# A change to a kernel

A Trainium2 kernel in raw Bass. Each change is traced through the code before it is run; then its result is given, and at the end why.

## The inputs

From the reference program:

~~~python
kernel_name = 'mk_conv_attn_hybrid_d2_conv_nhwc768_r4_b21587'
~~~

The reference program's inputs, by name, type and shape:

~~~text
x: float32 [16, 16, 16, 192]
L0_conv_W1: float32 [48, 192]
L0_conv_b1: float32 [48]
L0_conv_W2: float32 [192, 48]
L0_conv_b2: float32 [192]
L1_attn_Wq: float32 [192, 192]
L1_attn_bq: float32 [192]
L1_attn_Wk: float32 [192, 16]
L1_attn_bk: float32 [16]
L1_attn_Wv: float32 [192, 16]
L1_attn_bv: float32 [16]
L1_ffn_gate_w: float32 [8, 192]
L1_ffn_gate_bank: float32 [8, 192, 384]
L1_ffn_up_bank: float32 [8, 192, 384]
L1_ffn_down_bank: float32 [8, 384, 192]
~~~

## The kernel

This version passes the check below. Parts that the changes do not touch are left out, as marked.

~~~python
from contextlib import ExitStack
import concourse.bass as bass
from concourse import mybir
F32 = mybir.dt.float32
F32R = mybir.dt.float32r
I32 = mybir.dt.int32
U32 = mybir.dt.uint32
ALU = mybir.AluOpType
ACT = mybir.ActivationFunctionType
AX = mybir.AxisListType
P = 128
IMAGES, SIDE, C = 16, 16, 192
SEQ = SIDE * SIDE
TOKENS = IMAGES * SEQ
DH = 48
DP = 64
CB = C - P
HEADS, HD = 12, 16
QW = C + 3 * HD
KC, VC = C, C + 2 * HD
EXPERTS, HID = 8, 384
TILES = TOKENS // P
QT = 4
QUADS = TILES // QT
# ... lines 25 to 31 stand in the diff
EPS = 1e-5
SCALE = HD ** -0.5
def quad(i, s):
    return RING * i + s
def made(n):
    return n + 1 + RING
def freed(n):
    return n + 1
def bcast(ap, axis, n):
    v = ap.unsqueeze(axis)
    shape = list(v.shape)
# ... lines 43 to 52 stand in the diff
            return whole.enter_context(nc.sbuf_tensor(name, shape, dt))
        wa_hi = keep("wa_hi", [P, EXPERTS, 2 * HID], F32R)
        wa_lo = keep("wa_lo", [P, EXPERTS, 2 * HID], F32R)
        wb_hi = keep("wb_hi", [P, EXPERTS, 2 * HID], F32R)
        wb_lo = keep("wb_lo", [CB, EXPERTS, 2 * HID], F32R)
# ... lines 58 to 76 stand in the diff
    def sb(self, name, shape, dt=F32):
        return self.stack.enter_context(self.nc.sbuf_tensor(f"{self.phase}_{name}", shape, dt))
    def ps(self, name, shape):
        return self.stack.enter_context(self.nc.psum_tensor(f"{self.phase}_{name}", shape, F32))
    def sem(self, name):
        return self.stack.enter_context(self.nc.semaphore(f"{self.phase}_{name}"))
def conv_phase(nc, xs, mean, rstd, x_tiles, xT, w1, w2, lowpass, wgu, wa_hi, wa_lo, ytab, eye, ident):
    with ExitStack() as stack:
        a = Scope(nc, stack, "conv")
        w1a, w1b = a.sb("w1a", [P, DH]), a.sb("w1b", [CB + 1, DH])
        w2s = a.sb("w2s", [P, C])
# ... lines 88 to 94 stand in the diff
        stats, mv = a.sb("stats", [P, RING, QT, 6]), a.sb("mv", [P, RING, QT, 2])
        vtmp, half = a.sb("vtmp", [P, RING, QT]), a.sb("half", [P, 1])
        ps_w1, ps_f = a.ps("ps_w1", [P, RING, 512]), a.ps("ps_f", [P, RING, 512])
# ... lines 98 to 104 stand in the diff
        w1_done, fft_done, w2_done = a.sem("w1_done"), a.sem("fft_done"), a.sem("w2_done")
        gelu_done, abs_done, hi_done = a.sem("gelu_done"), a.sem("abs_done"), a.sem("hi_done")
        added, stats_done, mv_done = a.sem("added"), a.sem("stats_done"), a.sem("mv_done")
# ... lines 108 to 110 left out
        with nc.Block() as block:
            @block.sync
            def _(sp):
                sp.dma_start(w1a[:], w1[0:P, :]).then_inc(consts_in, 16)
                sp.dma_start(w1b[:], w1[P:C + 1, :]).then_inc(consts_in, 16)
                def load(i, s):
                    q = quad(i, s)
# ... lines 118 to 125 stand in the diff
                    sp.dma_start(stage[:, s], wgu[0:P, q, :]).then_inc(stage_in[s], 16)
                load(0, 0)
                sp.dma_start(lp[:], lowpass.rearrange("(h p) s -> p h s", p=P)).then_inc(consts_in, 16)
                sp.dma_start(w2s[0:DH + 1, :], w2).then_inc(consts_in, 16)
# ... lines 130 to 137 stand in the diff
                        load(i, s)
                        load_weights(i, s)
            @block.tensor
            def _(pe):
# ... lines 142 to 147 left out
                def in_product(i, s):
                    q = quad(i, s)
                    pe.wait_ge(xt_in[s], 32 * i + 32)
                    pe.wait_ge(gelu_done, freed(q))
                    for t in range(QT):
                        at = ps_w1[:, s, t * DH:(t + 1) * DH]
                        nc.tensor.matmul(at, xta[:, s, bass.ts(t, P)], w1a[:], start=True, stop=False)
                        last = nc.tensor.matmul(at, xtb[:, s, bass.ts(t, P)], w1b[:], start=False, stop=True)
                    last.then_inc(w1_done, 1)
                def lowpass_product(i, s):
                    q = quad(i, s)
                    pe.wait_ge(gelu_done, made(q))
                    pe.wait_ge(abs_done, freed(q))
                    for h in range(2):
                        last = nc.tensor.matmul(ps_f[:, s, 0:SEQ], g[:, s, h].rearrange("p m d -> p (m d)"),
                                                lp[:, h, :], start=(h == 0), stop=(h == 1))
                    last.then_inc(fft_done, 1)
                def out_product(i, s):
                    q = quad(i, s)
                    pe.wait_ge(abs_done, made(q))
                    pe.wait_ge(added, freed(q))
                    for m in range(2):
                        k = slice(DP * m, DP * m + DH + 1)
                        for h in range(2):
                            last = nc.tensor.matmul(ps_c[:, s, m, h * C:(h + 1) * C], yt[k, s, bass.ts(h, P)],
                                                    w2s[k, :], start=True, stop=True)
                    last.then_inc(w2_done, 1)
# ... lines 175 to 184 left out
                last = QUADS // RING - 1
# ... lines 186 to 189 left out
            def _(act):
# ... lines 191 to 195 left out
                def gelu(i, s):
                    q = quad(i, s)
                    act.wait_ge(w1_done, made(q))
                    act.wait_ge(fft_done, freed(q))
# ... lines 200 to 202 left out
                def magnitude(i, s):
                    q = quad(i, s)
                    act.wait_ge(fft_done, made(q))
                    act.wait_ge(w2_done, freed(q))
                    nc.scalar.activation(yt[:, s, :], ps_f[:, s, 0:SEQ], ACT.Abs,
                                         bias=y_bias[:, 0:1]).then_inc(abs_done, 1)
                def split(i, s):
                    act.wait_ge(stage_in[s], 16 * i + 16)
                    nc.scalar.activation(wa_hi[:, quad(i, s), :], stage[:, s], ACT.Copy).then_inc(hi_done, 1)
# ... lines 212 to 222 left out
                last = QUADS // RING - 1
# ... lines 224 to 226 left out
            def _(pool):
# ... lines 228 to 234 left out
                def split(i, s):
# ... lines 236 to 238 left out
                    nc.gpsimd.tensor_tensor(wa_lo[:, q, :], stage[:, s], wa_hi[:, q, :].bitcast(F32),
                                            ALU.subtract).then_inc(lo_done, 1)
# ... lines 241 to 249 left out
                last = QUADS // RING - 1
                split(last, 1)
                deviation(last, 0)
                deviation(last, 1)
            @block.vector
            def _(dve):
                nc.vector.memset(xtb[CB:CB + 1, :, :], 1.0).then_inc(bias_row, 1)
                dve.sem_inc(added, RING)
                dve.sem_inc(stats_done, RING)
# ... lines 259 to 273 stand in the diff
def row_statistics(nc, dve, q, s, xs, stats, mv, written, stats_done, mv_done, pow_done, mean_done, dve_turn):
    dve.wait_ge(written, made(q))
    dve.sem_inc(dve_turn, 1)
    for t in range(QT):
        ins = nc.vector.bn_stats(stats[:, s, t, :], xs[:, QT * q + t, :])
    ins.then_inc(stats_done, 1)
    dve.wait_ge(stats_done, made(q))
    dve.wait_ge(pow_done, freed(q))
    dve.wait_ge(mean_done, freed(q))
# ... lines 283 to 286 left out
def row_deviation(nc, pool, q, s, mv, vtmp, half, mean, rstd, mv_done, eps_done, pow_done, mean_done, pool_turn):
    pool.wait_ge(mv_done, made(q))
    pool.sem_inc(pool_turn, 1)
    nc.gpsimd.tensor_scalar(vtmp[:, s, :], mv[:, s, :, 1], EPS, None, ALU.add).then_inc(eps_done, 1)
    nc.gpsimd.tensor_copy(mean[:, bass.ts(q, QT)], mv[:, s, :, 0]).then_inc(mean_done, 1)
# ... lines 292 to 295 left out
def normalise(nc, dve, q, s, xs, mean, rstd, xn, tr_done, xn_done):
    dve.wait_ge(tr_done, freed(q))
    for t in range(QT):
        at = QT * q + t
        ins = nc.vector.tensor_scalar(xn[:, s, t, :], xs[:, at, :], mean[:, bass.ds(at, 1)],
                                      rstd[:, bass.ds(at, 1)], ALU.subtract, ALU.mult)
    ins.then_inc(xn_done, 1)
def transposes(nc, pe, q, s, xn, eye, ps_a, ps_b, xn_done, ev_done, tr_done):
    pe.wait_ge(xn_done, made(q))
    pe.wait_ge(ev_done, freed(q))
    for t in range(QT):
        nc.tensor.transpose(ps_a[:, s, bass.ts(t, P)], xn[:, s, t, 0:P], eye[:])
        ins = nc.tensor.transpose(ps_b[0:CB, s, bass.ts(t, P)], xn[:, s, t, P:C], eye[:])
    ins.then_inc(tr_done, 1)
def evacuate(nc, act, q, s, ps_a, ps_b, xa, xb, tr_done, used, ev_done):
    act.wait_ge(tr_done, made(q))
# ... lines 312 to 318 stand in the diff
        cos_t, sin_t = a.sb("cos_t", [P, QT, 24]), a.sb("sin_t", [P, QT, 24])
        xn = a.sb("xn", [P, RING, QT, C])
# ... lines 321 to 332 left out
        zero = a.sb("zero", [P, ROW])
        ps_a, ps_b = a.ps("ps_a", [P, RING, 512]), a.ps("ps_b", [P, RING, 512])
        ps_q = a.ps("ps_q", [P, RING, 2, 512])
        consts_in, stored, filled, bias_row = a.sem("consts_in"), a.sem("stored"), a.sem("filled"), a.sem("bias_row")
# ... lines 337 to 342 left out
        pv_done, res_done = a.sem("pv_done"), a.sem("res_done")
# ... lines 344 to 346 left out
        last = QUADS // RING - 1
        with nc.Block() as block:
            @block.sync
            def _(sp):
                sp.dma_start(wqa[:], wqkv[0:P, :]).then_inc(consts_in, 16)
                sp.dma_start(wqb[:], wqkv[P:C + 1, :]).then_inc(consts_in, 16)
                for h in range(2):
# ... lines 354 to 379 stand in the diff
                pe.sem_inc(qkv_done, RING)
                pe.wait_ge(consts_in, 6 * 16)
                pe.wait_ge(bias_row, 1)
                def turn(i, s):
                    transposes(nc, pe, quad(i, s), s, xn, eye, ps_a, ps_b, xn_done, ev_done, tr_done)
                def project(i, s):
                    q = quad(i, s)
                    pe.wait_ge(ev_done, made(q))
                    pe.wait_ge(cp_done, freed(q))
                    for t in range(QT):
                        at = ps_q[:, s, t // 2, (t % 2) * QW:(t % 2 + 1) * QW]
                        nc.tensor.matmul(at, xa[:, s, bass.ts(t, P)], wqa[:], start=True, stop=False)
                        ins = nc.tensor.matmul(at, xb[:, s, bass.ts(t, P)], wqb[:], start=False, stop=True)
# ... lines 393 to 404 stand in the diff
                act.sem_inc(ev_done, RING)
                act.sem_inc(cp_done, RING)
                act.sem_inc(ex_done, RING)
                act.sem_inc(hi_done, RING)
                def out_of_psum(i, s):
                    evacuate(nc, act, quad(i, s), s, ps_a, ps_b, xa, xb, tr_done, qkv_done, ev_done)
                def copy_qkv(i, s):
                    q = quad(i, s)
                    act.wait_ge(qkv_done, made(q))
                    act.wait_ge(prod_done, freed(q))
                    act.wait_ge(pv_done, freed(q))
                    for h in range(2):
                        ins = nc.scalar.activation(qkv[:, s, 2 * h:2 * h + 2, :],
                                                   ps_q[:, s, h, 0:2 * QW].rearrange("p (t c) -> p t c", t=2), ACT.Copy)
                    ins.then_inc(cp_done, 1)
                def exponential(i, s):
                    q = quad(i, s)
                    act.wait_ge(diff_done, made(q))
                    nc.scalar.activation(ex[:, s], diff[:, s], ACT.Exp, scale=SCALE).then_inc(ex_done, 1)
                def split(i, s):
# ... lines 425 to 433 stand in the diff
                with act.Fori(0, last) as i:
                    quad_work(i, 0, True)
                    quad_work(i, 1, True)
                quad_work(last, 0, True)
                quad_work(last, 1, False)
            @block.gpsimd
            def _(pool):
                for c in (lo_done, pow_done, eps_done, mean_done, kk_done, pv_done):
                    pool.sem_inc(c, RING)
                nc.gpsimd.memset(zero[:], 0.0).then_inc(filled, 1)
# ... lines 444 to 446 left out
                def rotate_key(i, s):
                    q = quad(i, s)
                    pool.wait_ge(cp_done, made(q))
                    pool.wait_ge(prod_done, freed(q))
                    pool.sem_inc(pool_turn, 1)
                    nc.gpsimd.tensor_tensor(ka[:], qkv[:, s, :, KC:KC + 24], cos_t[:], ALU.mult)
                    nc.gpsimd.tensor_tensor(kb[:], qkv[:, s, :, KC + 8:KC + 32], sin_t[:], ALU.mult).then_inc(rope_step, 1)
                    pool.wait_ge(rope_step, 3 * q + 1)
                    nc.gpsimd.tensor_tensor(kr[:], ka[:], kb[:], ALU.add).then_inc(rope_step, 1)
                    pool.wait_ge(rope_step, 3 * q + 2)
                    nc.gpsimd.tensor_tensor(kc[:], kr[:, :, 0:HD], cos_t[:, :, 0:HD], ALU.mult)
                    nc.gpsimd.tensor_tensor(kd[:], kr[:, :, 8:8 + HD], sin_t[:, :, 0:HD], ALU.mult).then_inc(rope_step, 1)
                    pool.wait_ge(rope_step, 3 * q + 3)
                    nc.gpsimd.tensor_tensor(kk[:, s], kc[:], kd[:], ALU.subtract).then_inc(kk_done, 1)
                def split(i, s):
# ... lines 462 to 464 left out
                    nc.gpsimd.tensor_tensor(wb_lo[:, q, :], stage[0:CB, s], wb_hi[0:CB, q, :].bitcast(F32),
                                            ALU.subtract).then_inc(lo_done, 1)
                def weigh_value(i, s):
                    q = quad(i, s)
                    pool.wait_ge(wt_done, made(q))
                    pool.wait_ge(res_done, freed(q))
                    pool.sem_inc(pool_turn, 1)
                    w = wt[:, s].rearrange("p (t h) -> p t h", t=QT)
                    for h in range(2):
                        t = slice(2 * h, 2 * h + 2)
                        ins = nc.gpsimd.tensor_tensor(pv[:, s, t], bcast(w[:, t, :], 3, HD),
# ... lines 476 to 495 left out
            def _(dve):
# ... lines 497 to 502 left out
                def scores(i, s):
                    q = quad(i, s)
                    dve.wait_ge(kk_done, made(q))
                    for h in range(2):
                        t = slice(2 * h, 2 * h + 2)
                        ins = nc.vector.tensor_tensor(
# ... lines 509 to 512 left out
                    nc.vector.tensor_reduce(score[:, s], prod[:].rearrange("p t h d -> p (t h) d"), AX.X,
                                            ALU.add).then_inc(score_done, 1)
                    dve.wait_ge(score_done, made(q))
                    nc.vector.tensor_tensor(diff[:, s], score[:, s], score[:, s], ALU.subtract).then_inc(diff_done, 1)
                def weights(i, s):
                    q = quad(i, s)
                    dve.wait_ge(ex_done, made(q))
                    nc.vector.tensor_scalar(den[:, s], ex[:, s], float(HEADS), None, ALU.mult).then_inc(den_done, 1)
# ... lines 521 to 523 left out
                    dve.wait_ge(pv_done, freed(q))
                    nc.vector.tensor_tensor(wt[:, s], den[:, s], rec[:, s], ALU.mult).then_inc(wt_done, 1)
                def residual(i, s):
                    q = quad(i, s)
                    dve.wait_ge(pv_done, made(q))
                    at = xs[:, bass.ts(q, QT), :]
                    nc.vector.tensor_tensor(at, at, pv[:, s].rearrange("p t h d -> p t (h d)"),
                                            ALU.add).then_inc(res_done, 1)
# ... lines 532 to 543 left out
                residual(last, 0)
                weights(last, 1)
                residual(last, 1)
def routing_phase(nc, xs, mean, rstd, eye, gate, tri, iotas, row_tiles, down, wd_hi, wd_lo,
                  idx_map, tile_col, tile_exp):
    E, T = EXPERTS, TILES
    with ExitStack() as stack:
        a = Scope(nc, stack, "route")
        ga, gb = a.sb("ga", [P, E]), a.sb("gb", [CB, E])
        trit = a.sb("trit", [P, P])
        ones = a.sb("ones", [P, P])
        io = a.sb("io", [P, MAPW])
# ... lines 556 to 564 stand in the diff
        lg, pr, tmp, m1, m2, tmp2 = (a.sb(n, [P, T, E]) for n in ("lg", "pr", "tmp", "m1", "m2", "tmp2"))
        both, gates, base = a.sb("both", [P, T, E]), a.sb("gates", [P, T, E]), a.sb("base", [P, T, E])
        tot, inc = a.sb("tot", [P, E, T]), a.sb("inc", [P, E, T])
# ... lines 568 to 579 stand in the diff
        ps_t, ps_m = a.ps("ps_t", [P, 512]), a.ps("ps_m", [P, 512])
        consts_in, gates_out = a.sem("consts_in"), a.sem("gates_out")
# ... lines 582 to 587 left out
        chosen, counted = a.sem("chosen"), a.sem("counted")
        gates_done = a.sem("gates_done")
        hot_done, map_done = a.sem("hot_done"), a.sem("map_done")
        last = QUADS // RING - 1
        consts = [(ga, gate[0:P, :]), (gb, gate[P:C, :]), (trit, tri)] + [
            (dst, src) for dst, src in zip((io, desc, off, first, idp, step, pad), iotas)]
        with nc.Block() as block:
            @block.sync
            def _(sp):
                for s in range(RING):
                    sp.sem_inc(rows_out[s], 32)
                for dst, src in consts:
                    sp.dma_start(dst[:], src).then_inc(consts_in, 16)
                def load_weights(i, s):
                    q = quad(i, s)
                    sp.wait_ge(lo_done, freed(q))
                    sp.dma_start(stage[:, s].rearrange("p (k c) -> p k c", k=3),
                                 down[q].rearrange("(k p) c -> p k c", p=P)).then_inc(stage_in[s], 16)
                def store(i, s):
                    q = quad(i, s)
                    sp.wait_ge(xn_done, made(q))
                    sp.dma_start(row_tiles[:, bass.ts(q, QT), 0:C], xn[:, s]).then_inc(rows_out[s], 16)
                    sp.dma_start(row_tiles[:, bass.ts(q, QT), C:GC], xn[:, s, :, P:C]).then_inc(rows_out[s], 16)
# ... lines 611 to 616 left out
                for s in range(RING):
                    sp.wait_ge(rows_out[s], 32 * (QUADS // RING + 1))
                sp.wait_ge(gates_out, 16)
            @block.gpsimd
            def _(pool):
                pool.sem_inc(lo_done, RING)
                nc.gpsimd.memset(ones[:], 1.0).then_inc(filled, 1)
                def split(i, s):
# ... lines 625 to 627 left out
                    nc.gpsimd.tensor_tensor(wd_lo[:, q, :], stage[:, s], wd_hi[:, q, :].bitcast(F32),
                                            ALU.subtract).then_inc(lo_done, 1)
# ... lines 630 to 633 left out
            def _(act):
                act.sem_inc(ev_done, RING)
                act.sem_inc(hi_done, RING)
                with act.Fori(0, QUADS // RING) as i:
                    for s in range(RING):
# ... lines 639 to 641 left out
                        nc.scalar.activation(wd_hi[:, q, :], stage[:, s], ACT.Copy).then_inc(hi_done, 1)
# ... lines 643 to 645 left out
            def _(pe):
# ... lines 647 to 651 left out
                def gate_product(i, s):
                    q = quad(i, s)
                    pe.wait_ge(ev_done, made(q))
                    for t in range(QT):
                        at = ps_g[:, bass.ds((QT * q + t) * E, E)]
# ... lines 657 to 672 left out
                nc.tensor.matmul(ps_t[:, 0:T * E], ones[:], flat, start=True, stop=True).then_inc(counted, 1)
# ... lines 674 to 685 left out
            def _(dve):
# ... lines 687 to 694 left out
                def then(ins):
                    ins.then_inc(chain, 1)
                    count[0] += 1
                    dve.wait_ge(chain, count[0])
                tt2, ts = nc.vector.tensor_tensor, nc.vector.tensor_scalar
                def reduce(dst, src, op):
                    then(nc.vector.tensor_reduce(dst, src, AX.X, op))
# ... lines 702 to 704 left out
                dve.wait_ge(gate_done, QUADS + RING)
# ... lines 706 to 708 left out
                tt2(lg[:], logits, over(mx), ALU.subtract).then_inc(diff_done, 1)
# ... lines 710 to 725 left out
                tt2(both[:], m1[:], m2[:], ALU.add).then_inc(chosen, 1)
# ... lines 727 to 733 left out
                tt2(gates[:], tmp[:], tmp2[:], ALU.add).then_inc(gates_done, 1)
# ... lines 735 to 739 left out
                then(tt2(tot[:], inc[:], tot[:], ALU.subtract))
                then(tt2(base[:], ps_p[:, 0:T * E].rearrange("p (t e) -> p t e", e=E), off[:], ALU.add))
                then(tt2(base[:], base[:], tot[:].rearrange("p e t -> p t e"), ALU.add))
                tt2(tmp[:], m1[:], base[:], ALU.mult)
                then(tt2(tmp2[:], m2[:], base[:], ALU.mult))
                nc.vector.tensor_reduce(pos[:, 0, :], tmp[:], AX.X, ALU.add)
                reduce(pos[:, 1, :], tmp2[:], ALU.add)
                then(nc.vector.tensor_copy(posi[:], pos[:]))
                ts(keyi[:, 0], posi[:], 7, None, ALU.arith_shift_right)
                then(ts(keyi[:, 1], posi[:], P - 1, None, ALU.bitwise_and))
                then(nc.vector.tensor_copy(keyb[:], keyi[:]))
                def hot(n, t, k, ring):
# ... lines 752 to 758 stand in the diff
                with dve.Fori(1, T) as t:
# ... lines 760 to 767 stand in the diff
                then(tt2(gc[:], ge[:], bcast(ce[:], 1, TILES_MAX), ALU.mult))
                e_j, start_j, a_j, b_j, c_j, d_j, v_j, w_j = (tt[:, k, :] for k in range(8))
                nc.vector.tensor_reduce(e_j, ge[:], AX.X, ALU.add)
                reduce(start_j, gc[:], ALU.add)
                ts(v_j, e_j, float(E), None, ALU.is_lt)
                then(tt2(a_j, J, start_j, ALU.subtract))
                then(nc.vector.scalar_tensor_tensor(out=b_j, in0=e_j, scalar=float(SLOTS), in1=a_j,
                                                    op0=ALU.mult, op1=ALU.add))
                then(ts(c_j, b_j, -float(MAPW), None, ALU.add))
                then(tt2(d_j, c_j, v_j, ALU.mult))
                ts(tile_col[:], d_j, float(MAPW), None, ALU.add)
# ... lines 779 to 802 stand in the diff
        silu_done, hid_done = a.sem("silu_done"), a.sem("hid_done")
        h_hi_done, h_lo_done, y_done = a.sem("h_hi_done"), a.sem("h_lo_done"), a.sem("y_done")
        N = TILES_MAX
        with nc.Block() as block:
            @block.gpsimd
            def _(pool):
                pool.sem_inc(idx_done, RING)
# ... lines 810 to 849 stand in the diff
                    pe.sem_inc(c, RING)
                def expert(i, r):
                    return pe.value_load(tile_exp[0:1, bass.ds(XR * i + r, 1)], min_val=0, max_val=EXPERTS - 1)
                def turn_x(i, r):
                    j, n, slot = XR * i + r, i + r // XR, r % XR
                    pe.wait_ge(gathered[slot], 16 * n + 16)
                    pe.wait_ge(x_lob_done, j + RING)
                    nc.tensor.transpose(ps_x[:, 0:P], xt[:, slot, 0:P], eye[:])
                    nc.tensor.transpose(ps_x[:, P:2 * P], xt[:, slot, P:GC], eye[:]).then_inc(xt_done, 1)
                def product(i, r, e, dst, col, read, done):
# ... lines 860 to 862 left out
                    pe.wait_ge(read, freed(j))
                    at = dst[:, s, 0:HID]
# ... lines 865 to 870 left out
                    nc.tensor.matmul(at, hb[0:CB, :], wb_lo[:, e, w], start=False, stop=True).then_inc(done, 1)
# ... lines 872 to 878 left out
                def down_product(i, r, e):
                    j, s = XR * i + r, r % RING
                    pe.wait_ge(h_lo_done, made(j))
                    pe.wait_ge(y_done, freed(j))
                    at = ps_y[:, s, 0:C]
# ... lines 884 to 894 left out
                def step(i, r, more=True):
# ... lines 896 to 916 left out
            def _(act):
                for c in (x_hi_done, silu_done, h_hi_done, y_done):
                    act.sem_inc(c, RING)
                def x_high(i, r):
                    j, s = XR * i + r, r % RING
                    act.wait_ge(xt_done, made(j))
                    act.wait_ge(up_done, freed(j))
                    nc.scalar.activation(x_hi[:, s, :], ps_x[:, 0:2 * P], ACT.Copy).then_inc(x_hi_done, 1)
                def silu(i, r):
                    j, s = XR * i + r, r % RING
                    act.wait_ge(gate_done, made(j))
                    act.wait_ge(hid_done, freed(j))
                    nc.scalar.activation(sg[:, s, :], ps_g[:, s, 0:HID], ACT.Silu).then_inc(silu_done, 1)
                def h_high(i, r):
                    j, s = XR * i + r, r % RING
                    act.wait_ge(ht_done, made(j))
                    act.wait_ge(y_mm, freed(j))
                    nc.scalar.activation(h_hi[:, s, :], ps_h[:, 0:HID], ACT.Copy).then_inc(h_hi_done, 1)
                def weigh(i, r):
# ... lines 936 to 943 stand in the diff
                for r in range(1, XR + 1):
# ... lines 945 to 959 stand in the diff
                    h_high(n, r - 1)
                    if r + 1 < XR:
# ... lines 962 to 968 stand in the diff
                for c in (x_lo_done, x_lob_done, hid_done, h_lo_done):
                    dve.sem_inc(c, RING)
                def x_low(i, r):
                    j, s = XR * i + r, r % RING
                    dve.wait_ge(x_hi_done, made(j))
                    dve.wait_ge(up_done, freed(j))
                    nc.vector.tensor_tensor(x_lo[:, s, :], ps_x[:, 0:P], x_hi[:, s, 0:P].bitcast(F32),
                                            ALU.subtract).then_inc(x_lo_done, 1)
                    b = x_hi[CB:P, s, P:2 * P]
                    nc.vector.tensor_tensor(b, ps_x[CB:P, P:2 * P], b.bitcast(F32), ALU.subtract).then_inc(x_lob_done, 1)
                def hidden(i, r):
# ... lines 980 to 982 left out
                    dve.wait_ge(ht_done, freed(j))
                    nc.vector.tensor_tensor(hid[:, s, :], ps_u[:, s, 0:HID], sg[:, s, :], ALU.mult).then_inc(hid_done, 1)
                def h_low(i, r):
                    j, s = XR * i + r, r % RING
                    dve.wait_ge(h_hi_done, made(j))
                    dve.wait_ge(y_mm, freed(j))
                    nc.vector.tensor_tensor(h_lo[:, s, :], ps_h[:, 0:HID], h_hi[:, s, :].bitcast(F32),
                                            ALU.subtract).then_inc(h_lo_done, 1)
# ... lines 991 to 993 left out
                with dve.Fori(0, N // XR - 1) as i:
# ... lines 995 to 998 left out
                n = N // XR - 1
                for r in range(1, XR):
                    h_low(n, r - 1)
                    if r + 1 < XR:
# ... lines 1003 to 1013 stand in the diff
    from concourse import mybir as mb
    from concourse.bass_utils import run_bass_kernel_spmd as run
    f = np.float32
    get = {k: np.asarray(v) for k, v in inputs.items()}
    x = get["x"].reshape(TOKENS, C)
    line = int((SIDE * SIDE * 0.25) ** 0.5 // 2)
    mask = np.zeros((SIDE, SIDE))
    mask[SIDE // 2 - line:SIDE // 2 + line, SIDE // 2 - line:SIDE // 2 + line] = 1.0
    unit = np.eye(SEQ).reshape(SEQ, SIDE, SIDE)
    spec = np.fft.fftshift(np.fft.fft2(unit, norm="forward"), axes=(-2, -1)) * mask
    low = np.fft.ifft2(np.fft.ifftshift(spec, axes=(-2, -1)), norm="forward").real.reshape(SEQ, SEQ)
    inv = (1.0 / 10000.0 ** (np.arange(0, HD, 2, dtype=f) / f(HD))).astype(f)
    ang = np.arange(SEQ, dtype=f)[:, None] * inv[None, :]
# ... lines 1027 to 1040 stand in the diff
    rows = lambda *v: np.ascontiguousarray(np.concatenate(v, 0))
    wk, bk = get["L1_attn_Wk"], get["L1_attn_bk"]
    wqkv = rows(np.concatenate([get["L1_attn_Wq"], wk, wk, get["L1_attn_Wv"]], 1),
                np.concatenate([get["L1_attn_bq"], bk, bk, get["L1_attn_bv"]])[None, :])
    arrays = {
        "x": np.ascontiguousarray(x),
        "xT": np.ascontiguousarray(x.T),
        "w1": rows(get["L0_conv_W1"].T, get["L0_conv_b1"][None, :]),
        "w2": rows(get["L0_conv_W2"].T, get["L0_conv_b2"][None, :]),
        "lowpass": low.astype(f),
        "wqkv": wqkv,
        "cos": np.concatenate([cos, cos, cos], 1),
# ... lines 1053 to 1069 left out
~~~

## The check

Each version is built for the chip and then run in the instruction-level simulator with its race detector on. The run must end, and the outputs must be finite and agree with the reference within bounds. A version can fail by a data race, a semaphore race, a deadlock, NaN or inf, wrong values, a read of memory that it has not written, or a refusal by the build. The simulator fills memory that was never written with NaN and refuses most reads of bytes that still belong to an earlier tile. The race detector takes semaphore waits and drains, with what follows from them, as order. Queue order serves between TensorE's matmuls and transposes, except in the row-tile case below; on another engine it does not order a compute instruction's write after an earlier compute instruction's read, whatever the distance. It also counts as data races, when nothing orders them, two engines on one PSUM bank and 32-partition quadrant, reads included; two matmuls from different row tiles of one tiling mode into one bank and quadrant; and two Pool instructions in which different Q7 cores both read or both write the same 16 partitions, the cores being counted from each operand's start partition. A wait on an engine's compute instruction covers its earlier compute instructions. Most reads of SBUF or PSUM bytes last written under another tensor's name are refused, padding included.

## Change 1, to the kernel above

~~~diff
--- before.py
+++ after.py
@@ -25,7 +25,8 @@
 RING = 2
 SLOTS = 32
 MAPW = EXPERTS * SLOTS
-XR = 4
+YR = 3
+XR = 6
 TILES_MAX = -(-(2 * TOKENS // P + EXPERTS - 1) // XR) * XR
 GC = C + CB
 ROW = GC + 8
@@ -43,10 +44,9 @@
     shape[axis] = n
     return v.broadcast_to(shape)
 def program(nc, x, xT, w1, w2, lowpass, wqkv, cos, sin, gate, wgu, down, tri, ident, iotas, ytab, out):
-    acc = nc.dram_tensor("acc", [TOKENS + P, C], F32)
+    chosen_rows = nc.dram_tensor("chosen_rows", [2 * TOKENS + P, C], F32)
     rows = nc.dram_tensor("rows", [TOKENS + P, ROW], F32)
     x_tiles = x.rearrange("(t p) c -> p t c", p=P)
-    acc_tiles = acc[0:TOKENS, :].rearrange("(t p) c -> p t c", p=P)
     row_tiles = rows[0:TOKENS, :].rearrange("(t p) c -> p t c", p=P)
     with ExitStack() as whole:
         def keep(name, shape, dt=F32):
@@ -58,19 +58,16 @@
         wd_hi = keep("wd_hi", [P, EXPERTS, 3 * C], F32R)
         wd_lo = keep("wd_lo", [P, EXPERTS, 3 * C], F32R)
         eye = keep("eye", [P, P])
-        idx_map = keep("idx_map", [P, MAPW + 1], I32)
+        idx_map = keep("idx_map", [P, MAPW + 1, 2], I32)
         tile_col = keep("tile_col", [P, TILES_MAX], I32)
         tile_exp = keep("tile_exp", [P, TILES_MAX], I32)
-        tokens_scope = ExitStack()
-        xs = tokens_scope.enter_context(nc.sbuf_tensor("xs", [P, TILES, C], F32))
-        mean = tokens_scope.enter_context(nc.sbuf_tensor("mean", [P, TILES], F32))
-        rstd = tokens_scope.enter_context(nc.sbuf_tensor("rstd", [P, TILES], F32))
+        xs = keep("xs", [P, TILES, C])
+        mean, rstd = keep("mean", [P, TILES]), keep("rstd", [P, TILES])
         conv_phase(nc, xs, mean, rstd, x_tiles, xT, w1, w2, lowpass, wgu, wa_hi, wa_lo, ytab, eye, ident)
-        attention_phase(nc, xs, mean, rstd, eye, wqkv, cos, sin, acc_tiles, acc, rows, wgu, wb_hi, wb_lo)
+        attention_phase(nc, xs, mean, rstd, eye, wqkv, cos, sin, rows, wgu, wb_hi, wb_lo)
         routing_phase(nc, xs, mean, rstd, eye, gate, tri, iotas, row_tiles, down, wd_hi, wd_lo,
                       idx_map, tile_col, tile_exp)
-        tokens_scope.close()
-        expert_phase(nc, eye, rows, acc, out, wa_hi, wa_lo, wb_hi, wb_lo, wd_hi, wd_lo, idx_map, tile_col, tile_exp)
+        expert_phase(nc, xs, eye, rows, chosen_rows, out, wa_hi, wa_lo, wb_hi, wb_lo, wd_hi, wd_lo, idx_map, tile_col, tile_exp)
 class Scope:
     def __init__(self, nc, stack, phase):
         self.nc, self.stack, self.phase = nc, stack, phase
@@ -88,7 +85,6 @@
         lp = a.sb("lp", [P, 2, SEQ])
         y_bias = a.sb("y_bias", [P, 1])
         xta, xtb = a.sb("xta", [P, RING, QT * P]), a.sb("xtb", [CB + 1, RING, QT * P])
-        xin = a.sb("xin", [P, RING, QT, C])
         g = a.sb("g", [P, RING, 2, 2, DP])
         yt = a.sb("yt", [P, RING, SEQ])
         stage = a.sb("stage", [P, RING, 2 * HID])
@@ -98,7 +94,7 @@
         ps_c = a.ps("ps_c", [P, RING, 2, 512])
         consts_in = a.sem("consts_in")
         xt_in = [a.sem(f"xt_in{s}") for s in range(RING)]
-        x_in = [a.sem(f"x_in{s}") for s in range(RING)]
+        x_in = [a.sem(f"x_in{s}") for s in range(4)]
         stage_in = [a.sem(f"stage_in{s}") for s in range(RING)]
         filled = a.sem("filled")
         bias_row = a.sem("bias_row")
@@ -118,8 +114,6 @@
                     sp.wait_ge(w1_done, freed(q))
                     sp.dma_start(xta[:, s, :], xT[0:P, bass.ts(q, QT * P)]).then_inc(xt_in[s], 16)
                     sp.dma_start(xtb[0:CB, s, :], xT[P:C, bass.ts(q, QT * P)]).then_inc(xt_in[s], 16)
-                    sp.wait_ge(added, freed(q))
-                    sp.dma_start(xin[:, s], x_tiles[:, bass.ts(q, QT), :]).then_inc(x_in[s], 16)
                 def load_weights(i, s):
                     q = quad(i, s)
                     sp.wait_ge(lo_done, freed(q))
@@ -130,8 +124,11 @@
                 sp.dma_start(w2s[DP:DP + DH + 1, :], w2).then_inc(consts_in, 16)
                 sp.dma_start(y_bias[:], ytab).then_inc(consts_in, 16)
                 sp.dma_start(eye[:], ident).then_inc(consts_in, 16)
+                load(0, 1)
+                for k, x_part in enumerate(x_in):
+                    part = slice(k * TILES // 4, (k + 1) * TILES // 4)
+                    sp.dma_start(xs[:, part, :], x_tiles[:, part, :]).then_inc(x_part, 16)
                 load_weights(0, 0)
-                load(0, 1)
                 load_weights(0, 1)
                 with sp.Fori(1, QUADS // RING) as i:
                     for s in range(RING):
@@ -259,15 +256,15 @@
                 dve.sem_inc(mv_done, RING)
                 def finish(i, s):
                     q = quad(i, s)
-                    dve.wait_ge(x_in[s], 16 * i + 16)
                     dve.wait_ge(w2_done, made(q))
                     for m in range(2):
+                        at = xs[:, bass.ts(2 * q + m, 2), :]
                         ins = nc.vector.tensor_tensor(
-                            xs[:, bass.ts(2 * q + m, 2), :],
-                            ps_c[:, s, m, 0:2 * C].rearrange("p (h c) -> p h c", h=2),
-                            xin[:, s, 2 * m:2 * m + 2, :], ALU.add)
+                            at, ps_c[:, s, m, 0:2 * C].rearrange("p (h c) -> p h c", h=2), at, ALU.add)
                     ins.then_inc(added, 1)
                     row_statistics(nc, dve, q, s, xs, stats, mv, added, stats_done, mv_done, pow_done, mean_done, dve_turn)
+                for x_part in x_in:
+                    dve.wait_ge(x_part, 16)
                 with dve.Fori(0, QUADS // RING) as i:
                     for s in range(RING):
                         finish(i, s)
@@ -312,7 +309,7 @@
     act.wait_ge(used, freed(q))
     nc.scalar.activation(xa[:, s, :], ps_a[:, s, :], ACT.Copy)
     nc.scalar.activation(xb[0:CB, s, :], ps_b[0:CB, s, :], ACT.Copy).then_inc(ev_done, 1)
-def attention_phase(nc, xs, mean, rstd, eye, wqkv, cos, sin, acc_tiles, acc, rows, wgu, wb_hi, wb_lo):
+def attention_phase(nc, xs, mean, rstd, eye, wqkv, cos, sin, rows, wgu, wb_hi, wb_lo):
     with ExitStack() as stack:
         a = Scope(nc, stack, "attn")
         wqa, wqb = a.sb("wqa", [P, QW]), a.sb("wqb", [CB + 1, QW])
@@ -354,26 +351,18 @@
                     sp.dma_start(cos_t[:, 2 * h:2 * h + 2, :], cos.rearrange("(h p) d -> p h d", p=P)).then_inc(consts_in, 16)
                     sp.dma_start(sin_t[:, 2 * h:2 * h + 2, :], sin.rearrange("(h p) d -> p h d", p=P)).then_inc(consts_in, 16)
                 sp.wait_ge(filled, 2)
-                sp.dma_start(acc[TOKENS:TOKENS + P, :], zero[:, 0:C]).then_inc(stored, 16)
                 sp.dma_start(rows[TOKENS:TOKENS + P, :], zero[:]).then_inc(stored, 16)
                 def load_weights(i, s):
                     q = quad(i, s)
                     sp.wait_ge(lo_done, freed(q))
                     sp.dma_start(stage[0:CB, s], wgu[P:C, q, :]).then_inc(stage_in[s], 16)
                     sp.dma_start(stage[CB:P, s], wgu[P:C, q, :]).then_inc(stage_in[s], 16)
-                def store(i, s):
-                    q = quad(i, s)
-                    sp.wait_ge(res_done, made(q))
-                    sp.dma_start(acc_tiles[:, bass.ts(q, QT), :], xs[:, bass.ts(q, QT), :]).then_inc(stored, 16)
                 load_weights(0, 0)
                 load_weights(0, 1)
                 with sp.Fori(1, QUADS // RING) as i:
                     for s in range(RING):
                         load_weights(i, s)
-                        store(i - 1, s)
-                store(last, 0)
-                store(last, 1)
-                sp.wait_ge(stored, 16 * (QUADS + 2))
+                sp.wait_ge(stored, 16)
             @block.tensor
             def _(pe):
                 pe.sem_inc(tr_done, RING)
@@ -393,12 +382,12 @@
                     ins.then_inc(qkv_done, 1)
                 turn(0, 0)
                 with pe.Fori(0, last) as i:
+                    project(i, 0)
                     turn(i, 1)
-                    project(i, 0)
+                    project(i, 1)
                     turn(i + 1, 0)
-                    project(i, 1)
+                project(last, 0)
                 turn(last, 1)
-                project(last, 0)
                 project(last, 1)
             @block.scalar
             def _(act):
@@ -425,9 +414,9 @@
                     act.wait_ge(stage_in[s], 32 * i + 32)
                     nc.scalar.activation(wb_hi[:, quad(i, s), :], stage[:, s], ACT.Copy).then_inc(hi_done, 1)
                 def quad_work(i, s, more):
+                    copy_qkv(i, s)
                     if more:
                         out_of_psum(i + (s + 1) // RING, (s + 1) % RING)
-                    copy_qkv(i, s)
                     split(i, s)
                     exponential(i, s)
                 out_of_psum(0, 0)
@@ -556,9 +545,9 @@
         desc = a.sb("desc", [P, T, E])
         off = a.sb("off", [P, T, E])
         first = a.sb("first", [P, E, T])
-        idp = a.sb("idp", [P, T])
+        idp = a.sb("idp", [P, 2, T])
         step = a.sb("step", [P, SLOTS])
-        pad = a.sb("pad", [P, 2])
+        pad = a.sb("pad", [P, 3])
         xn = a.sb("xn", [P, RING, QT, C])
         xa, xb = a.sb("xa", [P, RING, QT * P]), a.sb("xb", [CB, RING, QT * P])
         stage = a.sb("stage", [P, RING, 3 * C])
@@ -568,12 +557,12 @@
         red = a.sb("red", [P, 12, T])
         pos, keyb = a.sb("pos", [P, 2, T]), a.sb("keyb", [P, 2, 2, T])
         posi, keyi = a.sb("posi", [P, 2, T], I32), a.sb("keyi", [P, 2, 2, T], I32)
-        cnt = a.sb("cnt", [P, E, SLOTS])
         ce, cum = a.sb("ce", [P, E]), a.sb("cum", [P, E])
         ge, gc = a.sb("ge", [P, TILES_MAX, E]), a.sb("gc", [P, TILES_MAX, E])
         tt = a.sb("tt", [P, 8, TILES_MAX])
         hot_b = a.sb("hot_b", [P, RING, P], F32R)
         hot_a = a.sb("hot_a", [P, RING, MAPW], F32R)
+        cnt = m1[:].rearrange("p t e -> p (t e)").rearrange("p (e k) -> p e k", e=E)
         slot_v, slot_t = base[:].rearrange("p t e -> p (t e)"), both[:].rearrange("p t e -> p (t e)")
         ps_a, ps_b = a.ps("ps_a", [P, RING, 512]), a.ps("ps_b", [P, RING, 512])
         ps_g, ps_p = a.ps("ps_g", [P, 512]), a.ps("ps_p", [P, 512])
@@ -752,7 +741,7 @@
                     if n is not None:
                         dve.wait_ge(map_done, n - 1)
                     ts(hot_b[:, ring, :], io[:, 0:P], keyb[:, 1, k, bass.ds(t, 1)], None, ALU.is_equal)
-                    ts(hot_a[:, ring, :], io[:], keyb[:, 0, k, bass.ds(t, 1)], idp[:, bass.ds(t, 1)],
+                    ts(hot_a[:, ring, :], io[:], keyb[:, 0, k, bass.ds(t, 1)], idp[:, k, bass.ds(t, 1)],
                        ALU.is_equal, ALU.mult).then_inc(hot_done, 1)
                 hot(None, 0, 0, 0)
                 hot(None, 0, 1, 1)
@@ -760,8 +749,8 @@
                     hot(2 * t, t, 0, 0)
                     hot(2 * t + 1, t, 1, 1)
                 tot_e = inc[:, :, T - 1]
-                then(tt2(cnt[:], bcast(tot_e, 2, SLOTS), bcast(step[:], 1, E), ALU.is_gt))
-                reduce(ce[:], cnt[:], ALU.add)
+                then(tt2(cnt, bcast(tot_e, 2, SLOTS), bcast(step[:], 1, E), ALU.is_gt))
+                reduce(ce[:], cnt, ALU.add)
                 then(nc.vector.tensor_tensor_scan(cum[:], ones[:, 0:E], ce[:], 0.0, ALU.mult, ALU.add))
                 J = io[:, 0:TILES_MAX]
                 then(tt2(ge[:], bcast(J, 2, E), bcast(cum[:], 1, TILES_MAX), ALU.is_ge))
@@ -779,24 +768,32 @@
                 ts(tile_exp[:], e_j, float(E - 1), None, ALU.min)
                 dve.wait_ge(map_done, 2 * T)
                 then(nc.vector.tensor_copy(slot_v, ps_m[:, 0:MAPW]))
-                then(ts(slot_t, slot_v, 0.0, pad[:, 0:1], ALU.is_equal, ALU.mult))
-                nc.vector.scalar_tensor_tensor(out=idx_map[:, 0:MAPW], in0=slot_v, scalar=-1.0, in1=slot_t,
-                                               op0=ALU.add, op1=ALU.add)
-                nc.vector.tensor_copy(idx_map[:, MAPW:MAPW + 1], pad[:, 1:2])
-def expert_phase(nc, eye, rows, acc, out, wa_hi, wa_lo, wb_hi, wb_lo, wd_hi, wd_lo, idx_map, tile_col, tile_exp):
+                ts(slot_t, slot_v, 0.0, pad[:, 0:1], ALU.is_equal, ALU.mult)
+                size = tmp2[:].rearrange("p t e -> p (t e)")
+                stt = nc.vector.scalar_tensor_tensor
+                then(stt(out=size, in0=slot_v, scalar=-1.0, in1=slot_v, op0=ALU.mult, op1=ALU.max))
+                then(stt(out=slot_t, in0=size, scalar=-1.0, in1=slot_t, op0=ALU.add, op1=ALU.add))
+                then(ts(slot_v, slot_v, 0.0, float(TOKENS), ALU.is_le, ALU.mult))
+                nc.vector.tensor_copy(idx_map[:, 0:MAPW, 0], slot_t)
+                tt2(idx_map[:, 0:MAPW, 1], slot_t, slot_v, ALU.add)
+                nc.vector.tensor_copy(idx_map[:, MAPW, :], pad[:, 1:3])
+def expert_phase(nc, xs, eye, rows, chosen_rows, out, wa_hi, wa_lo, wb_hi, wb_lo, wd_hi, wd_lo, idx_map, tile_col, tile_exp):
     with ExitStack() as stack:
         a = Scope(nc, stack, "moe")
         xt = a.sb("xt", [P, XR, ROW])
-        idx = a.sb("idx", [P, XR], I32)
+        idx = a.sb("idx", [P, XR, 2], I32)
         x_hi = a.sb("x_hi", [P, RING, 2 * P], F32R)
         x_lo = a.sb("x_lo", [P, RING, P], F32R)
         sg, hid = a.sb("sg", [P, RING, HID]), a.sb("hid", [P, RING, HID])
         h_hi, h_lo = a.sb("h_hi", [P, RING, HID], F32R), a.sb("h_lo", [P, RING, HID], F32R)
-        y = a.sb("y", [P, RING, C])
+        y = a.sb("y", [P, YR, C])
+        pick = a.sb("pick", [P, RING, 2, QT, C])
         ps_x, ps_h = a.ps("ps_x", [P, 512]), a.ps("ps_h", [P, 512])
         ps_g, ps_u, ps_y = (a.ps(n, [P, RING, 512]) for n in ("ps_gt", "ps_u", "ps_y"))
         gathered = [a.sem(f"gathered{s}") for s in range(XR)]
-        scattered, copied = a.sem("scattered"), a.sem("copied")
+        scattered = [a.sem(f"scattered{s}") for s in range(YR)]
+        picked, out_stored = ([a.sem(f"{n}{s}") for s in range(RING)] for n in ("picked", "out_stored"))
+        sum_done, total_done = a.sem("sum_done"), a.sem("total_done")
         idx_done, pool_turn = a.sem("idx_done"), a.sem("pool_turn")
         xt_done, gate_done, up_done, ht_done, y_mm = (a.sem(n) for n in ("xt_done", "gate_done", "up_done", "ht_done", "y_mm"))
         x_hi_done, x_lo_done, x_lob_done = a.sem("x_hi_done"), a.sem("x_lo_done"), a.sem("x_lob_done")
@@ -810,40 +807,41 @@
                 def gather(i, r):
                     j, n, slot = XR * i + r, i + r // XR, r % XR
                     col = pool.value_load(tile_col[0:1, bass.ds(j, 1)], min_val=0, max_val=MAPW)
-                    nc.gpsimd.tensor_copy(idx[:, slot:slot + 1], idx_map[:, bass.ds(col, 1)]).then_inc(idx_done, 1)
+                    nc.gpsimd.tensor_copy(idx[:, slot, :], idx_map[:, bass.ds(col, 1), :]).then_inc(idx_done, 1)
                     pool.wait_ge(idx_done, made(j))
                     pool.sem_inc(pool_turn, 1)
                     nc.gpsimd.indirect_dma_start(
                         xt[:, slot, :], None, rows.ap(),
-                        bass.IndirectOffsetOnAxis(ap=idx[:, slot:slot + 1], axis=0)).then_inc(gathered[slot], 16)
+                        bass.IndirectOffsetOnAxis(ap=idx[:, slot, 0:1], axis=0)).then_inc(gathered[slot], 16)
                 def scatter(i, r):
                     j, slot = XR * i + r, r % XR
                     pool.wait_ge(y_done, made(j))
                     pool.sem_inc(pool_turn, 1)
                     nc.gpsimd.indirect_dma_start(
-                        acc.ap(), bass.IndirectOffsetOnAxis(ap=idx[:, slot:slot + 1], axis=0),
-                        y[:, slot % RING, :], None, compute_op=ALU.add).then_inc(scattered, 16)
+                        chosen_rows.ap(), bass.IndirectOffsetOnAxis(ap=idx[:, slot, 1:2], axis=0),
+                        y[:, slot % YR, :], None).then_inc(scattered[slot % YR], 16)
                 def landed(i, r):
-                    pool.wait_ge(scattered, 16 * (XR * i + r) + 16)
+                    pool.wait_ge(scattered[r % YR], 16 * (XR // YR * i + r // YR) + 16)
                     pool.sem_inc(pool_turn, 1)
-                for r in range(XR):
+                for r in range(XR - 1):
                     gather(0, r)
                 scatter(0, 0)
+                gather(0, XR - 1)
                 for r in range(1, XR):
+                    scatter(0, r)
                     landed(0, r - 1)
                     gather(0, r + XR - 1)
-                    scatter(0, r)
                 with pool.Fori(1, N // XR - 1) as i:
                     for r in range(XR):
+                        scatter(i, r)
                         landed(i, r - 1)
                         gather(i, r + XR - 1)
-                        scatter(i, r)
                 n = N // XR - 1
                 for r in range(XR):
-                    landed(n, r - 1)
+                    scatter(n, r)
                     if r == 0:
+                        landed(n, r - 1)
                         gather(n, XR - 1)
-                    scatter(n, r)
             @block.tensor
             def _(pe):
                 for c in (xt_done, gate_done, up_done, ht_done, y_mm):
@@ -936,8 +934,10 @@
                     j, slot, s = XR * i + r, r % XR, r % RING
                     e = act.value_load(tile_exp[0:1, bass.ds(j, 1)], min_val=0, max_val=EXPERTS - 1)
                     act.wait_ge(y_mm, made(j))
-                    nc.scalar.activation(y[:, s, :], ps_y[:, s, 0:C], ACT.Copy,
+                    nc.scalar.activation(y[:, r % YR, :], ps_y[:, s, 0:C], ACT.Copy,
                                          scale=xt[:, slot, bass.ds(GC + e, 1)]).then_inc(y_done, 1)
+                def y_free(i, r):
+                    act.wait_ge(scattered[r % YR], 16 * (XR // YR * i + r // YR))
                 x_high(0, 0)
                 x_high(0, 1)
                 silu(0, 0)
@@ -945,15 +945,15 @@
                     h_high(0, r - 1)
                     x_high(0, r + 1)
                     silu(0, r)
-                    if r >= 3:
-                        act.wait_ge(scattered, 16 * (r - 2))
+                    if r > YR:
+                        y_free(0, r - 1)
                     weigh(0, r - 1)
                 with act.Fori(1, N // XR - 1) as i:
                     for r in range(1, XR + 1):
                         h_high(i, r - 1)
                         x_high(i, r + 1)
                         silu(i, r)
-                        act.wait_ge(scattered, 16 * (XR * i + r - 2))
+                        y_free(i, r - 1)
                         weigh(i, r - 1)
                 n = N // XR - 1
                 for r in range(1, XR + 1):
@@ -962,7 +962,7 @@
                         x_high(n, r + 1)
                     if r < XR:
                         silu(n, r)
-                    act.wait_ge(scattered, 16 * (XR * n + r - 2))
+                    y_free(n, r - 1)
                     weigh(n, r - 1)
             @block.vector
             def _(dve):
@@ -1003,11 +1003,39 @@
                         x_low(n, r + 1)
                     hidden(n, r)
                 h_low(n, XR - 1)
+                with dve.Fori(0, QUADS // RING) as i:
+                    for s in range(RING):
+                        q = quad(i, s)
+                        dve.wait_ge(picked[s], 32 * i + 32)
+                        nc.vector.tensor_tensor(pick[:, s, 0], pick[:, s, 0], pick[:, s, 1],
+                                                ALU.add).then_inc(sum_done, 1)
+                        dve.wait_ge(sum_done, q + 1)
+                        at = xs[:, bass.ts(q, QT), :]
+                        nc.vector.tensor_tensor(at, at, pick[:, s, 0], ALU.add).then_inc(total_done, 1)
             @block.sync
             def _(sp):
-                sp.wait_ge(scattered, 16 * N)
-                sp.dma_start(out, acc[0:TOKENS, :]).then_inc(copied, 16)
-                sp.wait_ge(copied, 16)
+                out_tiles = out.rearrange("(t p) c -> p t c", p=P)
+                picks = chosen_rows[0:2 * TOKENS, :].rearrange("(k t p) c -> k p t c", k=2, p=P)
+                for r in range(YR):
+                    sp.wait_ge(scattered[r], 16 * N // YR)
+                def load(i, s):
+                    q = quad(i, s)
+                    for k in range(2):
+                        sp.dma_start(pick[:, s, k], picks[k, :, bass.ts(q, QT), :]).then_inc(picked[s], 16)
+                def store(i, s):
+                    q = quad(i, s)
+                    sp.wait_ge(total_done, q + 1)
+                    sp.dma_start(out_tiles[:, bass.ts(q, QT), :], xs[:, bass.ts(q, QT), :]).then_inc(out_stored[s], 16)
+                load(0, 0)
+                load(0, 1)
+                with sp.Fori(1, QUADS // RING) as i:
+                    for s in range(RING):
+                        store(i - 1, s)
+                        load(i, s)
+                for s in range(RING):
+                    store(QUADS // RING - 1, s)
+                for s in range(RING):
+                    sp.wait_ge(out_stored[s], 16 * QUADS // RING)
 def kernel(**inputs):
     import numpy as np
     import concourse.bacc as bacc
@@ -1027,14 +1055,15 @@
     cos, sin = np.cos(ang).astype(f), np.sin(ang).astype(f)
     rep = lambda v: np.ascontiguousarray(np.broadcast_to(v.astype(f).reshape(1, -1), (P, v.size)))
     p = np.arange(P)
+    token = (p[:, None] + P * np.arange(TILES)[None, :] + 1).astype(f)
     iotas = [
         rep(np.arange(MAPW)),
         rep(np.tile(EXPERTS - np.arange(EXPERTS), TILES)),
         rep(np.tile(TOKENS * np.arange(EXPERTS), TILES)),
         rep(np.tile((np.arange(TILES) > 0), EXPERTS)),
-        (p[:, None] + P * np.arange(TILES)[None, :] + 1).astype(f),
+        np.stack([token, -token], 1),
         rep(P * np.arange(SLOTS)),
-        np.stack([TOKENS + 1 + p, TOKENS + p], 1).astype(f),
+        np.stack([TOKENS + 1 + p, TOKENS + p, 2 * TOKENS + p], 1).astype(f),
     ]
     ytab = np.zeros((P, 1), f)
     ytab[[DH, DP + DH]] = 1.0
~~~

### Trace

**Step 1, the hunks in order.**
- Constants: YR=3 is new and XR goes 4→6. TILES_MAX = ceil(71/6)·6 = 72 (it was 72 with XR=4).
- `program`: `acc` is replaced by `chosen_rows` [8320, C]; `idx_map` becomes [P, 257, 2]; `xs`, `mean`, `rstd` live to the end.
- Conv: `xin` goes, four `x_in` semaphores load `xs` directly, and `finish` adds in place.
- Attention: the `acc` stores and their waits go; PE and ACT orders change.
- Routing: `idp` is [P,2,T], `pad` is [P,3], `cnt` becomes a view of `m1`, and the map is signed.
- Expert: `idx` has two columns, `y` a ring of 3, `scattered` three semaphores; the scatter is a plain write; DVE and SP gain a final sum over `pick`.
- Host: the `idp` and `pad` arrays.

**Step 2, space.** Kept bytes per partition: 4·24576 + 2·18432 + 512 + 2056 + 288 + 288 + 24576 + 256 = 163144. The routing tensors:
- ga, gb 64; trit and ones 1024; io 1024; desc, off and first 3072.
- idp 256, step 128, pad 12, xn 6144, xa and xb 8192, stage 4608.
- six [P,T,E] tensors 6144, three more 3072, tot and inc 2048, red 1536.
- pos, keyb, posi and keyi 1536; ce and cum 64; ge and gc 4608; tt 2304; hot_b and hot_a 3072.

These sum to 48908, which gives 212052. The Trainium skill's SBUF page gives 224 KiB less 16 KiB of descriptor scratch, that is about 208 KiB. It fits by about 750 bytes, and the removed `cnt` makes the room. The expert phase adds 36336 to 163144 (199480). Attention grows by only 1028 bytes; some of its allocations are left out.

**Step 3, conv.** Does DVE read `xs` before it lands? `for x_part in x_in: dve.wait_ge(x_part, 16)` stands before the loop, with one DMA per semaphore. `load` still has `w1_done` for `xta` reuse; the removed `added` wait guarded only `xin`. The in-place operand has one PSUM and one SBUF input, which is legal.

**Step 4, attention order.** Trip 0: turn(0), evac 0, project(0), ACT copy 0, PE turn(1), ACT evac 1, project(1). ACT copy 1 then comes before evac 2, and PE has project(1) before turn(2), so both sides agree. Could copy q stall on pv q-2 while DVE stands in a normalise? normalise(q+1) waits for turn(q-1), which follows project(q-2), and that needs only evac(q-2). The old ACT order put evac(q+1) ahead of copy(q), so DVE normalise(q+1) cannot have stood behind scores(q). The printed lines show no cycle; DVE's loop is left out. Last quad: project(6), turn(7), project(7), matched by ACT.

**Step 5, removed stores.** `stored` now gets one increment of 16 and is waited at 16. The removed `res_done` waits guarded reads for DMAs that no longer exist.

**Step 6, signed map.** For a first choice v = token+1; size-1 = token; `is_le` gives 0; the scatter row is token. For a second choice v = -(token+1), giving token and 4096+token. Empty: slot_t = 4097+p-1 = 4096+p and scatter row 8192+p. `pad[:, 1:3]` gives the same pair for column MAPW. All stay below 8320. Each dependent DVE operation follows a `then`; the unwaited `slot_t` write is covered by the `then` on `size`. `m1` has its last printed read at `tmp` before a `then`, and `tmp2` is free likewise. Lines 710 to 739 are partly left out.

**Step 7, idx copy.** The output `idx[:, slot, :]` is [P,2] and the input is [P,1,2]. Element counts agree. Whether the builder demands equal rank is not shown and cannot carry the verdict.

**Step 8, ring counts.** `landed(i,-1)` uses semaphore 2 and value 16(2i-1)+16 = 32i; scatter 6i-1 is the 2i-th of its class, so it matches. `landed(i,3)` uses semaphore 0 and 16(2i+1)+16, also right. `y_free(i,0)` waits 32i on semaphore 0, which is scatter 6i-3, the previous user of `y[:,0]`. First trip, r=4: 16 for tile 3, correct. The SP wait on `scattered` is 16·72//3 = 384 = 24 scatters per semaphore. `idx` and `xt` slots are refilled after `landed` of their old tile. Two scatters never fly on one semaphore: tile j+3 needs `weigh`, which waited for tile j. This closes.

**Step 9, destinations of scatters.** What orders scatter j against scatter j+1 now? The old loop had `landed(i, r - 1)` before `scatter(i, r)`. The new one reads `scatter(i, r)`, then `landed(i, r - 1)`. Before scatter j+1 Pool knows only that j-1 landed; `y_done` of j+1 brings in only scatter j-2 through `y_free`. So j and j+1 are both in flight, and in the tail j+2 may be too. The Trainium skill's DMA page says that two DMAs on one queue are not ordered; only the completion semaphore orders them.

Real rows differ between tiles, because token and choice name one row each. Empty slots do not: partition p of every tile writes row 8192+p. Routed tiles number at most 71 of 72 and, with part-filled experts, usually around 68. The trailing tiles all use column MAPW, so two neighbours there each write rows 8192 to 8319. Even with 71 used, tile 71 is all padding and meets tile 70 wherever that last expert tile has empty slots. These are two DRAM writes of the same bytes with nothing between them. The values there are never read, since `picks` stops at row 8192, so numbers stay right, but the accesses still overlap.

**Step 10, final sum.** `picked[s]` at 32i+32 matches two loads per trip. `load(i,s)` follows `store(i-1,s)`, whose `total_done` wait covers the reads of `pick`. `out_stored` ends at 64, four stores. Rows 0 to 8191 are all written, and SP waited for every scatter.

**Step 11, weighing.** Space, deadlock, counts and values close on the printed lines. The open fault is the pair of unordered scatters onto shared padding rows, met at neighbouring padded tiles. It depends on the detector following the indirect destinations, whether by row or by whole tensor. The forecast is a data race in DRAM, with real doubt because the overlap is harmless in value.

Verdict before the run: it fails with a data race (chance of passing: 45 in 100).

### Result

The version failed with a data race.

~~~text
RaceCondition: Single-core race (core 0)
WRITE(chosen_rows) without proper synchronization with prior op WRITE(chosen_rows) that updates moe_scattered2 to 368, but this WRITE only waited on moe_scattered2 >= 352. Both are SDMA packets (numbered per (queue, engine) ring, over the whole run, in the order their producers registered them): prior is packet #140 on SWDGE queue 0 (qPoolDynamic) engine 8; current is packet #141 on SWDGE queue 0 (qPoolDynamic) engine 8: same ring (engine 8), but no packet from #140 up to (not including) #141 carries DMB or WB, and a bit on the later packet itself orders nothing before it. Remedy: DMB or WB on [cut]
Prior Instruction I-2667 :  PL DMACopy out=[dt.float32@chosen_rows_set:[[192, 8320], [1, 192]]] in=[dt.float32@moe_y_set+384:[[576, 128], [1, 192]], dt.int32@moe_idx_set+5:[[12, 128], [1, 1]], R[Pool_last_index_2665]] queue=qPoolDynamic mode=Copy oob_is_err=True cce_op=AluOpType.bypass single_packet=False ant_dge_precooked=False  update:S[moe_scattered2]+=16
Current Instruction I-2672 :  PL DMACopy out=[dt.float32@chosen_rows_set:[[192, 8320], [1, 192]]] in=[dt.float32@moe_y_set:[[576, 128], [1, 192]], dt.int32@moe_idx_set+7:[[12, 128], [1, 1]], R[Pool_last_index_2670]] queue=qPoolDynamic mode=Copy oob_is_err=True cce_op=AluOpType.bypass single_packet=False ant_dge_precooked=False  update:S[moe_scattered0]+=16
~~~

## Trying a fix

Step 9 found it: scattered2 reaching 368 is tile 68, y slot 2; the current scatter is tile 69, with only tile 65's 352 awaited. The remedy text is cut. Landing j-1 before scatter j covers every neighbouring pair, including all three loops and their tail.

~~~diff
--- before.py
+++ after.py
@@ -829,17 +829,17 @@
                 gather(0, XR - 1)
                 for r in range(1, XR):
+                    landed(0, r - 1)
                     scatter(0, r)
-                    landed(0, r - 1)
                     gather(0, r + XR - 1)
                 with pool.Fori(1, N // XR - 1) as i:
                     for r in range(XR):
+                        landed(i, r - 1)
                         scatter(i, r)
-                        landed(i, r - 1)
                         gather(i, r + XR - 1)
                 n = N // XR - 1
                 for r in range(XR):
+                    landed(n, r - 1)
                     scatter(n, r)
                     if r == 0:
-                        landed(n, r - 1)
                         gather(n, XR - 1)
             @block.tensor
~~~

Every scatter now follows the full completion of its predecessor, so shared padding rows have ordered writers. At i = 1, `landed(i, -1)` asks 32 of scattered2, which tile 5 supplies; the tail counts follow the same rule. Each wait concerns a scatter already issued, and gathers run far enough ahead, so no new cycle appears. Space is unchanged. The plain write and ring of three stay, but scatters no longer overlap. A later fault in the final sum remains the main risk. Chance of passing: 89 in 100.

The patched version passed the check.

The pass confirms that the waits order the shared-row writers. The fault is cured, though neighbours with disjoint rows are now ordered as well, so the patch gives up the overlap of scatters that the change introduced. The try's "only tile 65's 352 awaited" holds for that semaphore alone: `y_free` also brought in tile 66. No run tested the three moved waits singly, and the patched version was not run on a chip.

## Why change 1 failed

The deciding rule, from the Trainium skill's DMA page, is that a write after an earlier write is ordered by a wait on the earlier DMA's completion and not by sharing a queue. Before the change, `landed(i, r - 1)` stood ahead of each following scatter, and the tail had it unconditionally. By the code a chip would lose no value, since `picks` stops at `2 * TOKENS` and the contested rows are never read.

The trace in hindsight. The forecast was right, and step 9 decided it with the true cause. Step 9's "Before scatter j+1 Pool knows only that j-1 landed" fails in the tail. Before tile 69, Pool's own last wait covers tile 65, and `y_done` adds tile 66 through `y_free`; tile 67 is not covered. The step's next remark, that j+2 may also be in flight in the tail, is right. Step 4's "that needs only evac(q-2)" is false: `project` also waits for `cp_done`, which is copy q-4. Its conclusion rested partly on DVE's left-out loop. "Usually around 68" was a guess. On step 11's doubt, a report in the tail instead of at the first neighbouring pair suggests that the detector follows the destination rows and not the whole tensor.

To carry over. When a completion wait is moved behind the next indirect scatter, or dropped in an unrolled tail, list which scatters can be in flight together and compare their destination rows, padding rows included.
